# A change to a kernel

A Trainium2 kernel in raw Bass. Each change is traced through the code before it is run; then its result is given, and at the end why.

## The inputs

From the reference program:

~~~python
kernel_name = 'mk_gps_d2_gnn_r16_e6b60b'
~~~

The reference program's inputs, by name, type and shape:

~~~text
x: float32 [6250, 256]
src: int32 [100000]
dst: int32 [100000]
edge_attr_10: float32 [100000, 10]
edge_attr_4: float32 [100000, 4]
L0_gnn_W1: float32 [256, 1024]
L0_gnn_b1: float32 [1024]
L0_gnn_gamma: float32 [1024]
L0_gnn_beta: float32 [1024]
L0_gnn_W2: float32 [1024, 256]
L0_gnn_b2: float32 [256]
L0_mix_w_norm1: float32 [256]
L0_mix_w_qkv: float32 [256, 768]
L0_mix_w_out: float32 [256, 256]
L0_mix_b_out: float32 [256]
L0_mix_w_norm2: float32 [256]
L0_ffn_router_w1: float32 [256, 128]
L0_ffn_router_b1: float32 [128]
L0_ffn_router_w2: float32 [128, 6]
L0_ffn_router_b2: float32 [6]
L0_ffn_expert_w1: float32 [6, 256, 256]
L0_ffn_expert_b1: float32 [6, 256]
L0_ffn_expert_w2: float32 [6, 256, 256]
L0_ffn_expert_b2: float32 [6, 256]
L0_ffn_expert_w3: float32 [6, 256, 256]
L0_ffn_expert_b3: float32 [6, 256]
L1_gnn_w_00_0: float32 [64, 64]
L1_gnn_w_11_0: float32 [64, 64]
L1_gnn_w_01_1: float32 [64, 64]
L1_gnn_w_10_1: float32 [64, 64]
L1_gnn_fc_w1: float32 [10, 64]
L1_gnn_fc_w2: float32 [64, 1]
L1_mix_Wqkv: float32 [1536, 256]
L1_mix_Wout: float32 [256, 512]
L1_mix_bout: float32 [256]
L1_ffn_Wr: float32 [256, 8]
L1_ffn_br: float32 [8]
L1_ffn_W1: float32 [8, 256, 512]
L1_ffn_b1: float32 [8, 512]
L1_ffn_W2: float32 [8, 512, 256]
L1_ffn_b2: float32 [8, 256]
L1_ffn_gamma: float32 [256]
L1_ffn_beta: float32 [256]
~~~

## The kernel

This version passes the check below. Parts that the changes do not touch are left out, as marked.

~~~python
import math
from contextlib import ExitStack
import concourse.bass as bass
from concourse import mybir
F32 = mybir.dt.float32
I32 = mybir.dt.int32
U32 = mybir.dt.uint32
ALU = mybir.AluOpType
ACT = mybir.ActivationFunctionType
AX = mybir.AxisListType.X
ds = bass.ds
N, D, E = 6250, 256, 100000
P = 128
TN = 125
BN = 2 * TN
NB = N // BN
# ... lines 17 to 26 left out
HID = 1024
# ... lines 28 to 32 left out
MUL = 64
SPREAD = 4.0
SPAN = 2 * P * N / E * (1 + 4.5 / math.sqrt(2 * P))
JOB = 2 * P
CAP = 26 * JOB
NJ = (2 * N + NE0 * (JOB - 1)) // JOB
RW = 258
NPADS = NE0 + NJ - -(-2 * N // JOB)
ORDER5 = [NB - 2, NB - 1, *range(NB - 2)]
BATCHES = [*((b, b + 2) for b in range(0, NB - 3, 2)), *((b, b + 1) for b in range(NB - 3, NB))]
RING = 12
RB = 20
RING1 = RB * TN
RADIAL = 1.679177 / 8.0
class Steps:
    def __init__(self, sem, *names):
        self.sem, self.names, self.at = sem, names, 0
    def done(self, ins, name):
        assert self.names[self.at % len(self.names)] == name, (self.names, self.at, name)
        self.at += 1
        ins.then_inc(self.sem, 1)
    def wait(self, eng, i, name):
        value = i * len(self.names) + self.names.index(name) + 1
        if not isinstance(value, int) or value > 0:
            eng.wait_ge(self.sem, value)
class Landing:
    def __init__(self, sems, per=1):
        self.sems, self.per = sems, per
    def start(self, ins, u):
        ins.then_inc(self.sems[u], 16)
# ... lines 63 to 65 left out
    def wait(self, eng, u, h):
        value = 16 * self.per * (h + 1)
        if not isinstance(value, int) or value > 0:
            eng.wait_ge(self.sems[u], value)
def pipeline(eng, n, stages, unroll=2, loop=True):
    deepest = max(lag for _, lag in stages)
    steps = n + deepest
    first = deepest + unroll
    def one(s, k=None):
        for fn, lag in stages:
            i = s - lag
            if k is not None:
                fn(k * unroll + i, i % unroll, k + i // unroll)
            elif 0 <= i < n:
                fn(i, i % unroll, i // unroll)
    turns = max(0, (n - first) // unroll)
    if turns < 2 or not loop:
        first, turns = steps, 0
    for s in range(min(first, steps)):
        one(s)
    if turns:
        with eng.Fori(0, turns) as k:
            for u in range(unroll):
                one(first + u, k)
    for s in range(first + turns * unroll, steps):
        one(s)
def gps_kernel(nc, A, out):
    top = ExitStack()
    sem_names = iter(range(10000))
    def sem(name):
        return top.enter_context(nc.semaphore(f"{name}_{next(sem_names)}"))
# ... lines 97 to 99 left out
    class Phase:
# ... lines 101 to 108 left out
        def sb(self, name, shape, dt=F32):
            return self.ctx.enter_context(nc.sbuf_tensor(f"{self.name}_{name}", shape, dt))
# ... lines 111 to 113 left out
        def steps(self, name, *names):
            return Steps(self.sem(name), *names)
        def landing(self, name, slots, per=1):
            return Landing([self.sem(f"{name}{u}") for u in range(slots)], per)
    def sb(name, shape, dt=F32):
        return top.enter_context(nc.sbuf_tensor(name, shape, dt))
# ... lines 120 to 127 left out
    with top:
# ... lines 129 to 134 left out
        neg_half = sb("neg_half", [P, 16])
# ... lines 136 to 147 left out
        HC = HID // P
        gin_scale = layer0.enter_context(nc.sbuf_tensor("gin_scale", [P, HC], F32))
        gin_bias = layer0.enter_context(nc.sbuf_tensor("gin_bias", [P, HC], F32))
        hid = layer0.enter_context(nc.sbuf_tensor("gin_hid", [P, 2, HC, BN], F32))
# ... lines 152 to 160 left out
        z_d = scratch("z_d", (2 * N + NPADS * JOB, D))
# ... lines 162 to 175 left out
        with nc.Block() as block:
            @block.gpsimd
            def _(e):
# ... lines 179 to 182 left out
                e.memset(neg_half[:, :], -0.5).then_inc(s_const, 1)
# ... lines 184 to 187 left out
        def chained(e, ins, s, box):
            box[0] += 1
            ins.then_inc(s, 1)
# ... lines 191 to 207 left out
        MEETS = [(int(reach(k * P, -1)) // TN, min(int(reach(min(k * P + P, E) - 1, 1)), N - 1) // TN)
# ... lines 209 to 212 left out
        with Phase("p0") as ph:
# ... lines 214 to 230 left out
            pre = ph.sb("pre", [TN, 2, NT])
            rs = ph.sb("rs", [TN, 2, NT])
# ... lines 233 to 236 left out
            LT = 2 * LB
            x_in = ph.landing("xin", NB // LB, 2)
            xn_out = ph.sem("xn_out")
            pres = ph.steps("pres", "pre")
            root = ph.steps("root", "r0", "r1")
            shifted = ph.steps("shifted", "shift")
            normed = ph.steps("normed", *(str(t) for t in range(LT)))
            with nc.Block() as block:
# ... lines 245 to 279 left out
                def _(e):
# ... lines 281 to 284 left out
                    for tab, side in ((lo_t, 0), (hi_t, 1)):
                        k = 0
                        while k < NTILE:
                            run = next((q for q in range(k, NTILE) if MEETS[q][side] != MEETS[k][side]), NTILE)
                            ins = e.memset(tab[:, k:run], float((MEETS[k][side] + side) * TN))
                            k = run
                        ins.then_inc(s_tab, 1)
                    for w in sorted(set(WINS)):
                        g, n = WINS.index(w), WINS.count(w)
                        ins = e.memset(win_t[:, g:g + n], float(w))
                    ins.then_inc(s_tab, 1)
                    for b in range(NB // LB):
                        pres.wait(e, b, "pre")
                        at = slice(LT * b, LT * (b + 1))
                        for k in range(2):
                            root.done(e.tensor_tensor(rs[:, k, at], pre[:, k, at], neg_half[0:TN, 0:LT], ALU.pow), f"r{k}")
                @block.scalar
                def _(e):
                    for b in range(NB // LB):
                        shifted.wait(e, b, "shift")
                        at = slice(LT * b, LT * (b + 1))
                        for t in range(LT):
                            k = LT * b + t
                            normed.done(e.activation(xn[:, k, :], xin[:, k, :], ACT.Identity,
                                                     bias=shift[:, k:k + 1], scale=rs[:, 0, k:k + 1]), str(t))
                        normed.wait(e, b, str(LT - 1))
# ... lines 311 to 314 left out
                def _(e):
                    box = [0]
                    s_v = ph.sem("v")
                    def step(ins):
                        chained(e, ins, s_v, box)
                    def row_stats(b):
                        x_in.wait(e, b, 0)
                        for k in range(LT * b, LT * (b + 1)):
                            ins = e.bn_stats(st[:, k, :], xin[:, k, :])
                        step(ins)
                        for k in range(2 * LB * b, 2 * LB * (b + 1)):
                            ins = e.bn_aggr(mv[:, k, :], st[:, k, :])
                        step(ins)
                        at = slice(2 * LB * b, 2 * LB * (b + 1))
                        step(e.tensor_scalar(pre[:, 0, at], mv[:, at, 1], 1.0, LN_EPS, ALU.mult, ALU.add))
                        pres.done(e.tensor_scalar(pre[:, 1, at], mv[:, at, 1], 1.0 + 1e-6, 1e-6 * LN_EPS,
                                                  ALU.mult, ALU.add), "pre")
                    def shifts(b):
                        at = slice(2 * LB * b, 2 * LB * (b + 1))
                        root.wait(e, b, "r0")
                        shifted.done(e.scalar_tensor_tensor(shift[:, at], mv[:, at, 0], -1.0, rs[:, 0, at],
                                                            ALU.mult, ALU.mult), "shift")
                    def ratios(b):
                        at = slice(LT * b, LT * (b + 1))
                        root.wait(e, b, "r1")
                        step(e.tensor_tensor(ratio[:, at], rs[:, 0, at], rs[:, 1, at], ALU.mult))
                        step(e.tensor_tensor(ratio[:, at], ratio[:, at], pre[:, 0, at], ALU.mult))
# ... lines 342 to 503 left out
        with Phase("g1") as ph:
# ... lines 505 to 511 left out
            hst = ph.sb("hst", [P, HC, NB, 6])
            vecs = ph.sb("vecs", [P, 3, HC])
            hmv = ph.sb("hmv", [P, HC, 2])
            tmp = ph.sb("tmp", [P, 2, HC])
# ... lines 516 to 557 left out
            s_w, s_w1, s_c, s_z, s_d, s_v, s_bn, s_ws, s_set, s_var, s_inv, s_parts, s_wz, s_wm = (
# ... lines 559 to 570 left out
            stat = ph.steps("stat", "0", "1", "2", "3")
# ... lines 572 to 590 left out
            roots = ph.steps("roots", "root")
# ... lines 592 to 612 left out
            UPS = []
# ... lines 614 to 619 left out
            UPQ = [[u + 4 + (3 if i + 1 < NB else 1) * q for i, u in enumerate(UPS)] for q in range(4)]
# ... lines 621 to 632 left out
            with nc.Block() as block:
# ... lines 634 to 704 left out
                def _(e):
# ... lines 706 to 717 left out
                    def blocks(i):
# ... lines 719 to 721 left out
                        e.memset(wm[:, :, :], 0.0).then_inc(s_wz, 1)
                        e.memset(diag[:, :], 0.0).then_inc(s_d, 1)
                        e.wait_ge(s_d, 1)
                        for q in range(4):
                            qs = slice(q * HD0, (q + 1) * HD0)
                            e.memset(diag[qs, qs], 1.0).then_inc(s_d, 1)
                    timeline(LAST_STEP, (TILES, [(gather, 0)]), ([14], [(blank_rows, 0)]), ([30], [(blocks, 0)]))
                    e.wait_ge(s_var, 1)
                    e.tensor_tensor(tmp[:, 1, :], tmp[:, 0, :], neg_half[:, 0:HC], ALU.pow).then_inc(s_inv, 1)
                @block.scalar
                def _(e):
                    def copy_xr(i):
                        xturn.wait(e, i, "T")
                        proj.wait(e, i - 1, "q")
                        xcopy.done(e.activation(xrT[:, :, :], ps[:, 4, 0:2 * BN].rearrange("p (c n) -> p c n", c=DC),
                                                ACT.Copy), "T")
                    def acts_kv(t):
                        def stage(i):
                            proj.wait(e, i, f"kv{t}")
                            feat.wait(e, i - 1, "k")
                            acts.done(e.activation(ek[:, t, :], ps[0:TN, 6 + t, 0:D], ACT.Exp), f"ek{t}")
                            acts.done(e.activation(rk[:, t, :], ps[0:TN, 6 + t, 0:D], ACT.Relu), f"rk{t}")
                            kvs.wait(e, i - 1, "kv")
                            acts.done(e.activation(v1[:, t, :, 0:P], ps[0:TN, 6 + t, D:2 * D].rearrange("p (c n) -> p c n", c=DC),
                                                   ACT.Copy), f"v{t}")
                        return stage
# ... lines 748 to 753 left out
                    def square(i):
                        hsum.wait(e, i, "h")
                        sqs.wait(e, i - 1, "sq")
                        roots.wait(e, i - AR, "root")
                        sqs.done(e.activation(sq[:, :], hh[:, i % AR, :], ACT.Square,
                                              accum_out=ss[:, i % AR:i % AR + 1]), "sq")
                    def root(i):
# ... lines 761 to 764 left out
                        roots.done(e.activation(rr[:, i % AR:i % AR + 1], ss[:, i % AR:i % AR + 1], ACT.Sqrt,
                                                bias=eps[:, 0:1], scale=1.0 / D), "root")
# ... lines 767 to 771 left out
                    def zero(b):
                        formed.wait(e, (b - RB) // 2, "h")
                        pads = [ring[:, :, RING1:RING1 + WIN]] if b % RB == 0 else []
                        for part in (*pads, ring[:, :, cols(b)]):
                            ins = e.activation(part, iota[:, 0:1].unsqueeze(2).broadcast_to([P, DC, part.shape[2]]), ACT.Copy)
                        blank.done(ins, "zero")
                    def copy_up(q):
                        def stage(i):
                            up.wait(e, i, str(q))
                            stat.wait(e, i - 2, str(q))
                            h_out.wait(e, i % 2, i // 2 - 1)
                            upcopy.done(e.activation(hid[:, i % 2, 2 * q:2 * q + 2, :],
                                                     ps[:, 5 + (4 * i + q) % 2, 0:2 * BN].rearrange("p (k n) -> p k n", k=2),
                                                     ACT.Copy), str(q))
                        return stage
# ... lines 787 to 793 left out
                        silu.done(e.activation(hs[:, :, :], ps[:, 7, 0:UU * C1].rearrange("p (u c) -> p u c", u=UU),
                                               ACT.Silu, scale=K1 ** -0.5), "silu")
                    timeline(LAST_STEP,
                             (ZERO, [(zero, 0)]), (EDGE, [(do_silu, 7), (copy_emb, 3)]),
                             (QKV, [(acts_q, 20), (acts_kv(1), 17), (acts_kv(0), 15), (copy_xr, 10)]),
                             (ATT, [(one_plus, 26), (root, 20), (square, 17)]),
                             *((UPQ[q], [(copy_up(q), 2)]) for q in (3, 2, 1, 0)))
                @block.vector
                def _(e):
                    e.memset(kv_acc[:, :], 0.0).then_inc(s_set, 1)
                    e.wait_ge(s_set, 1)
                    def scale_weights(i):
                        e.wait_ge(s_w, 32)
                        for c in range(DC):
# ... lines 808 to 876 left out
                    def divide(i):
# ... lines 878 to 882 left out
                        zs.done(e.reciprocal(den[:, :, :], den[:, :, :]), "inv")
# ... lines 884 to 893 left out
                    def invert(i):
                        roots.wait(e, i, "root")
                        gate.wait(e, i - AR, "g")
                        inverse.done(e.reciprocal(rr[:, i % AR:i % AR + 1], rr[:, i % AR:i % AR + 1]), "inv")
# ... lines 898 to 921 left out
                    def stats(q):
                        def stage(i):
                            upcopy.wait(e, i, str(q))
                            for c in (2 * q, 2 * q + 1):
                                ins = e.bn_stats(hst[:, c, i, :], hid[:, i % 2, c, :])
                            stat.done(ins, str(q))
                        return stage
                    timeline(LAST_STEP,
                             (ADDS, [(accumulate, 0)]), (UPS, [(form_h, 1)]), (GROUPS, [(make_hot, 1)]),
                             ([4], [(scale_weights, 0)]), ([60], [(message_maps, 0)]),
                             (QKV, [(acc_kv, 25), (feat_q, 22), (feat_k, 19), (scale_x, 6)]),
                             (MIX, [(mix_copy, 3), (mix_turned, 1), (mix_parts, 0)]),
                             (ATT, [(finish, 29), (invert, 23), (add_h, 15), (divide, 10), (add_xb, 8)]),
                             *((UPQ[q], [(stats(q), 4)]) for q in (3, 2, 1, 0)),
                             (WTS, [(copy_weights, 3)]), (EDGE, [(radial, 9)]), ([EDGE[-1]], [(scale_chunk, 13)]))
                    stat.wait(e, NB - 1, "3")
                    e.wait_ge(s_wm, len(MAPS))
                    box = [0]
                    def step(ins):
                        chained(e, ins, s_v, box)
                    for c in range(HC):
                        ins = e.bn_aggr(hmv[:, c, :], hst[:, c, :, :].rearrange("p b k -> p (b k)"))
                        ins.then_inc(s_v, 1)
                    box[0] = HC
                    e.wait_ge(s_v, HC)
                    b1, gamma, beta = (vecs[:, k, :] for k in range(3))
                    e.tensor_scalar(tmp[:, 0, :], hmv[:, :, 1], 1.0, 1e-5, ALU.mult, ALU.add).then_inc(s_var, 1)
                    e.wait_ge(s_bn, 48)
                    e.wait_ge(s_inv, 1)
                    step(e.tensor_tensor(gin_scale[:, :], tmp[:, 1, :], gamma, ALU.mult))
                    step(e.tensor_tensor(hmv[:, :, 0], hmv[:, :, 0], gin_scale[:, :], ALU.mult))
                    step(e.tensor_tensor(gin_bias[:, :], beta, hmv[:, :, 0], ALU.subtract))
                @block.tensor
                def _(e):
                    def sums(g):
                        w = WINS[g]
                        landed.wait(e, g % GB, g // GB)
# ... lines 959 to 980 left out
                    def project_kv(t):
                        def stage(i):
                            xcopy.wait(e, i, "T")
                            acts.wait(e, i - 1, f"v{t}")
                            if i == 0:
                                e.wait_ge(s_ws, DC)
                            for c in range(DC):
                                mm = e.matmul(ps[0:TN, 6 + t, :], xrT[:, c, t * TN:(t + 1) * TN],
                                              wqkv[:, c, D:3 * D], start=(c == 0), stop=(c == DC - 1))
                            proj.done(mm, f"kv{t}")
                        return stage
# ... lines 992 to 1075 left out
                    def project_up(q):
                        def stage(i):
                            n = 4 * i + q
                            formed.wait(e, i, "h")
                            if n >= 2:
                                upcopy.wait(e, (n - 2) // 4, str((n - 2) % 4))
                            for k in range(2):
                                f = (2 * q + k) * P
                                for c in range(DC):
                                    mm = e.matmul(ps[:, 5 + n % 2, k * BN:(k + 1) * BN], w1[:, c, f:f + P],
                                                  hT[:, i % 2, c, :], start=(c == 0), stop=(c == DC - 1))
                            up.done(mm, str(q))
                        return stage
                    timeline(LAST_STEP,
# ... lines 1090 to 1092 left out
                             *((UPQ[q], [(project_up(q), 0)]) for q in (3, 2, 1, 0)), (UPS, [(turn_h, 0)]),
# ... lines 1094 to 1108 left out
        class RowNorm:
            def __init__(self, ph, name, writes, tiles=2, bufs=2, mv=None, rs=None):
# ... lines 1111 to 1113 left out
                self.pre = ph.sb(f"{name}_pre", [TN, bufs, tiles])
                self.rs = ph.sb(f"{name}_rs", [TN, bufs, tiles]) if rs is None else rs
                self.stats = ph.steps(f"{name}_stats", *(f"stats{t}" for t in range(tiles)), *(f"aggr{t}" for t in range(tiles)),
                                      "pre")
                self.root = ph.steps(f"{name}_root", "root")
                self.norm = ph.steps(f"{name}_norm", *writes)
                self.last = writes[-1]
            def row_stats(self, e, i, u, x):
                self.norm.wait(e, i - self.bufs, self.last)
                for t in range(self.tiles):
                    self.stats.done(e.bn_stats(self.st[:, u, t, :], x[:, t, :]), f"stats{t}")
                self.stats.wait(e, i, f"stats{self.tiles - 1}")
                e.sem_inc(s_held["DVE"], 1)
                for t in range(self.tiles):
                    self.stats.done(e.bn_aggr(self.mv[:, u, t, :], self.st[:, u, t, :]), f"aggr{t}")
                self.stats.wait(e, i, f"aggr{self.tiles - 1}")
                self.stats.done(e.tensor_scalar(self.pre[:, u, :], self.mv[:, u, :, 1], 1.0, LN_EPS,
                                                ALU.mult, ALU.add), "pre")
            def roots(self, e, i, u):
                self.stats.wait(e, i, "pre")
                self.root.done(e.tensor_tensor(self.rs[:, u, :], self.pre[:, u, :], neg_half[0:TN, 0:self.tiles],
                                               ALU.pow), "root")
            def scaled(self, e, u, t, dst, src):
                return e.tensor_scalar(dst, src, self.mv[:, u, t, 0:1], self.rs[:, u, t:t + 1],
# ... lines 1138 to 1162 left out
        with Phase("p5") as ph:
# ... lines 1164 to 1166 left out
            rows1 = ph.sb("rows1", [TN, 2 * RING, RW])
# ... lines 1168 to 1173 left out
            before = ph.sb("before", [TN, TN])
# ... lines 1175 to 1197 left out
            done = ph.sb("done", [P, NJ, NE0])
# ... lines 1199 to 1205 left out
            s_w, s_z, s_k, s_kv, s_v, s_tail = (ph.sem(n) for n in ("w", "z", "k", "kv", "v", "tail"))
            s_count, s_pad = ph.sem("count"), ph.sem("pad")
            h_in, xp_in = ph.landing("h", 2), ph.landing("xp", 2)
            sent = ph.landing("sent", RING, 4)
            relu = ph.steps("relu", *(str(c) for c in range(HC)))
            down = ph.steps("down", "rows")
            sums1 = ph.steps("sums", "b2", "x1")
            ln = RowNorm(ph, "ln", ("f0", "f1"))
# ... lines 1214 to 1225 left out
            MARKS = [POS[hi - 1] for lo, hi in BATCHES]
            def at_batch(fn):
                return lambda b: fn(b, 2 * ORDER5[BATCHES[b][0]], 2 * ORDER5[BATCHES[b][1] - 1] + 2)
            SEND, due = {}, 0
            for b, (lo, hi) in enumerate(BATCHES):
# ... lines 1231 to 1235 left out
            def ring(i):
                return 2 * (i % RING)
# ... lines 1238 to 1246 left out
            def at_of(b):
                return 2 * BATCHES[b][0]
            with nc.Block() as block:
                @block.sync
                def _(e):
# ... lines 1252 to 1269 left out
                            h_in.start(e.dma_start(hid[:, slot(i), :, :].rearrange("p c n -> p (c n)"),
                                                   h1_d[ds(ORDER5[i], 1), :, :].rearrange("b p n -> (b p) n")), slot(i))
                        sums1.wait(e, i - 2, "x1")
                        xp_in.start(e.dma_start(xp[:, i % 2, :, :], rows_of(xp_d, ORDER5[i])), i % 2)
                    e.wait_ge(s_tail, 1)
                    pad_tails(e, range(0, NE0, 2))
                    e.wait_ge(s_pad, 32 * NPADS)
                @block.scalar
                def _(e):
                    def bn_relu(half):
                        def stage(i):
                            if i >= 2:
                                h_in.wait(e, slot(i), (i - 2) // 2)
                            for c in range(HC // 2 * half, HC // 2 * (half + 1)):
                                relu.done(e.activation(hid[:, slot(i), c, :], hid[:, slot(i), c, :], ACT.Relu,
                                                       bias=gin_bias[:, c:c + 1], scale=gin_scale[:, c:c + 1]), str(c))
                        return stage
                    def copy(i):
# ... lines 1288 to 1304 left out
                    timeline(LAST_STEP, (MARKS, [(at_batch(exp_gap), 17), (at_batch(exp_logits), 13)]),
                             (POS, [(router_relu, 10), (copy, 9), (bn_relu(0), 0), (bn_relu(1), 1)]))
# ... lines 1307 to 1310 left out
                def _(e):
                    e.wait_ge(s_w2, 16)
                    def rows(t, half):
                        def stage(i):
                            if t == half == 0:
                                sums1.wait(e, i - 2, "b2")
                            for c in range(HC // 2 * half, HC // 2 * (half + 1)):
                                if t == 0:
                                    relu.wait(e, i, str(c))
                                mm = e.matmul(ps[0:TN, i % 2, t * D:(t + 1) * D], hid[:, slot(i), c, t * TN:(t + 1) * TN],
                                              w2[:, c, :], start=(c == 0), stop=(c == HC - 1))
                            if t == half == 1:
                                down.done(mm, "rows")
                        return stage
                    def turned(i):
                        ln.norm.wait(e, i, "f1")
# ... lines 1327 to 1365 left out
                def _(e):
# ... lines 1367 to 1376 left out
                    def scatter(q):
                        i, t, k = q // 4, q // 2 % 2, q % 2
                        b = next(n for n, (lo, hi) in enumerate(BATCHES) if lo <= i < hi)
                        placed.wait(e, b, "slots")
                        e.sem_inc(s_held["Pool"], 1)
                        at = 2 * ORDER5[i] + t
                        sent.start(e.indirect_dma_start(
                            jobs_d, bass.IndirectOffsetOnAxis(ap=slots[:, k, at:at + 1], axis=0),
                            rows1[:, ring(i) + t, :], None), i % RING)
                    timeline(LAST_STEP, (POS, [(lambda i: ln.roots(e, i, i % 2), 6)]), (list(SEND), [(scatter, 0)]))
                    for r in range(RING):
                        sent.wait(e, r, (NB - 1 - r) // RING)
                @block.vector
                def _(e):
                    box = [0]
                    def step(ins):
                        chained(e, ins, s_v, box)
                    def wide(x, n):
                        return x.unsqueeze(2).broadcast_to([TN, n, NE0])
# ... lines 1396 to 1403 left out
                    def x1_of(i):
# ... lines 1405 to 1416 left out
                        ln.row_stats(e, i, u, x1)
                    def f1_of(i):
                        ln.root.wait(e, i, "root")
                        turn.wait(e, i - RING, "turn")
                        sent.wait(e, i % RING, i // RING - 1)
                        for t in range(2):
                            ln.norm.done(ln.scaled(e, i % 2, t, rows1[:, ring(i) + t, 0:D], x1s[:, 2 * ORDER5[i] + t, :]), f"f{t}")
# ... lines 1424 to 1430 left out
                    def shift(b, lo, hi):
                        kept.wait(e, BATCHES[b][1] - 1, "logits")
# ... lines 1433 to 1443 left out
                    def choose_first(b, lo, hi):
# ... lines 1445 to 1447 left out
                        step(e.reciprocal(big[:, at], big[:, at]))
                        step(e.tensor_tensor(prob[:, at, :], lg[:, at, :], wide(big[:, at], n), ALU.mult))
                        pick(0, at, n, meta[:, at, 1])
                        r = ring(BATCHES[b][0])
# ... lines 1452 to 1454 left out
                    def choose_second(b, lo, hi):
# ... lines 1456 to 1459 left out
                        for t in range(n):
                            k = at_of(b) + t
                            ins = e.tensor_tensor(sofar[:, k + 1, :], sofar[:, k, :], taken[:, lo + t, :], ALU.add)
                            if t + 1 < n:
                                step(ins)
                        marked.done(ins, "sofar")
                        marked.wait(e, b, "sofar")
                    def place_rows(b, lo, hi):
# ... lines 1468 to 1478 left out
                        step(e.reciprocal(gates[:, at, 0], big[:, at]))
# ... lines 1480 to 1508 left out
        with Phase("p6") as ph:
            WB, XB, YB, ZB = 3, 4, 4, 3
# ... lines 1511 to 1515 left out
            yj = ph.sb("yj", [P, YB, 2, D])
            goes = ph.sb("goes", [P, YB, 2])
            to = ph.sb("to", [P, YB, 2], I32)
# ... lines 1519 to 1523 left out
            y_out = ph.landing("yj", YB, 2)
# ... lines 1525 to 1531 left out
            up = [ph.steps(n, "mm") for n in ("a", "b", "c")]
            act = [ph.steps(n, "c0", "c1") for n in ("ra", "rb")]
            ysum = ph.steps("ysum", "y")
            mixed = ph.steps("mixed", "a0", "a1", "b0", "b1")
            ln = RowNorm(ph, "ln", ("s0", "v0", "s1", "v1"), bufs=NB, mv=xm_mv, rs=xm_rs)
            shift = ph.sb("shift", [TN, ZB, 2])
            shifted = ph.steps("shifted", "shift")
            mturn = ph.steps("mturn", "turn")
            mcopied = ph.steps("mcopied", "T")
            def section(u, k):
                return wj[:, u, k * WSEC:(k + 1) * WSEC].rearrange("p (c n) -> p c n", c=DC)
            with nc.Block() as block:
                @block.sync
                def _(e):
                    def load(j, u, h):
# ... lines 1547 to 1551 left out
                    pipeline(e, NJ, [(load, 0)], loop=False)
                    for u in range(YB):
                        y_out.wait(e, u, (NJ - 1 - u) // YB)
# ... lines 1555 to 1558 left out
                    def store(i, u, h):
                        ln.norm.wait(e, i, "v1")
                        m_out.start_rows(e, rows_of(xm_d[0:N, :], i), xm[:, i % ZB, :, :], i % ZB)
                    pipeline(e, NB, [(load_z, 0), (store, ZB - 1)], loop=False)
# ... lines 1563 to 1565 left out
                def _(e):
# ... lines 1567 to 1571 left out
                    def relu(k, hk):
                        def stage(j, u, h):
                            up[k].wait(e, j, "mm")
                            up[k + 1].wait(e, j - 2, "mm")
                            for c in range(DC):
                                at = BSEC + k * DC + c
                                act[k].done(e.activation(hk[:, u, c, :], ps[:, 2 * k + u, c * JOB:(c + 1) * JOB],
                                                         ACT.Relu, bias=wj[:, j % WB, at:at + 1]), f"c{c}")
                        return stage
                    pipeline(e, NJ, [(relu(1, h2), 2), (relu(0, h1), 1), (copy_x, 0)], loop=False)
                    def normed(i, u, h):
# ... lines 1583 to 1586 left out
                        for t in range(2):
                            for name, to, x in (("s", xm[:, r, t, 0:MUL], acc[:, r, t, 0:MUL]),
                                                ("v", xm[:, r, t, MUL:D].rearrange("p (m i) -> p i m", m=3),
                                                 acc[:, r, t, MUL:D].rearrange("p (i m) -> p i m", m=3))):
                                ln.norm.done(e.activation(to, x, ACT.Identity, bias=shift[:, r, t:t + 1],
                                                          scale=ln.rs[:, i, t:t + 1]), f"{name}{t}")
                    def copy(i, u, h):
                        mturn.wait(e, i, "turn")
                        t_out.wait(e, i % ZB, i // ZB - 1)
                        mcopied.done(e.activation(xmT[:, i % ZB, :], ps[:, 6 + u, 0:2 * BN], ACT.Copy), "T")
                        mcopied.wait(e, i, "T")
                        t_out.start(e.dma_start(xmT_d[ds(i, 1), :, :].rearrange("b p n -> (b p) n"),
                                                xmT[:, i % ZB, :]), i % ZB)
                    pipeline(e, NB, [(copy, 1), (normed, 0)], loop=False)
                    for u in range(ZB):
                        t_out.wait(e, u, (NB - 1 - u) // ZB)
                @block.tensor
                def _(e):
                    def turn_x(j, u, h):
                        x_in.wait(e, j % XB, j // XB)
                        copied.wait(e, j - 1, "x")
# ... lines 1608 to 1612 left out
                    def layer(k, src):
                        def stage(j, u, h):
                            if k == 0:
                                weights.wait(e, j, "w")
                                copied.wait(e, j, "x")
                            else:
                                act[k - 1].wait(e, j, "c1")
                            act[k].wait(e, j - 2, "c1")
                            w = section(j % WB, k)
                            for o in range(DC):
                                for c in range(DC):
                                    mm = e.matmul(ps[:, 2 * k + u, o * JOB:(o + 1) * JOB], w[:, c, o * P:(o + 1) * P],
                                                  src[:, u, c, :], start=(c == 0), stop=(c == DC - 1))
                            up[k].done(mm, "mm")
                        return stage
# ... lines 1628 to 1636 left out
                    pipeline(e, NJ, [(layer_c, 3), (layer(1, h1), 2), (layer(0, xT), 1), (turn_x, 0)], loop=False)
                    def turned(i, u, h):
                        ln.norm.wait(e, i, "v1")
# ... lines 1640 to 1648 left out
                    pipeline(e, NB, [(turned, 0)], loop=False)
                @block.gpsimd
                def _(e):
                    def send(j, u, h):
                        ysum.wait(e, j, "y")
                        ids.wait(e, j, "to")
                        e.sem_inc(s_held["Pool"], 1)
# ... lines 1656 to 1662 stand in the diff
                def _(e):
                    e.wait_ge(s_w6, 16 * NLOAD6)
                    def prepare(j, u, h):
                        up[2].wait(e, j - WB, "mm")
                        x = e.value_load(job_expert[0:1, j:j + 1], min_val=0, max_val=NE0 - 1)
                        weights.done(e.tensor_copy(wj[:, j % WB, :],
                                                   wall[:, ds(x, 1), :].rearrange("p e w -> p (e w)")), "w")
                    def address(j, u, h):
                        x_in.wait(e, j % XB, j // XB)
                        y_out.wait(e, j % YB, j // YB - 1)
                        ids.done(e.tensor_scalar(goes[:, j % YB, :], xr[:, j % XB, :, D + 1], job_rank[:, j:j + 1], float(N),
                                                 ALU.not_equal, ALU.mult), "goes")
                        ids.wait(e, j, "goes")
                        ids.done(e.tensor_tensor(to[:, j % YB, :], goes[:, j % YB, :], xr[:, j % XB, :, D], ALU.add), "to")
                    def add_b3(j, u, h):
                        up[2].wait(e, j, "mm")
                        y_out.wait(e, j % YB, j // YB - 1)
                        ysum.done(e.tensor_tensor(yj[:, j % YB, :, :], ps[:, 4 + u, :].rearrange("p (t f) -> p t f", t=2),
                                                  wj[:, j % WB, 3 * WSEC:BSEC].unsqueeze(1).broadcast_to([P, 2, D]),
                                                  ALU.add), "y")
                    pipeline(e, NJ, [(add_b3, 3), (address, 1), (prepare, 0)], loop=False)
                    def mix(i, u, h):
                        r = i % ZB
                        z_in.wait(e, r, i // ZB)
                        ln.norm.wait(e, i - ZB, "v1")
# ... lines 1688 to 1690 left out
                                    mixed.wait(e, i, f"a{t}")
                                mixed.done(e.scalar_tensor_tensor(
                                    acc[:, r, t, :], z[:, r, k, t, :], gates[:, 2 * i + t, k:k + 1],
                                    acc[:, r, t, :] if k else x1s[:, 2 * i + t, :], ALU.mult, ALU.add), f"{name}{t}")
                        mixed.wait(e, i, "b1")
                        ln.row_stats(e, i, i, acc[:, r, :, :])
                    def shift_of(i, u, h):
                        ln.root.wait(e, i, "root")
                        ln.norm.wait(e, i - ZB, "v1")
                        shifted.done(e.scalar_tensor_tensor(shift[:, i % ZB, :], ln.mv[:, i, :, 0], -1.0, ln.rs[:, i, :],
                                                            ALU.mult, ALU.mult), "shift")
                    pipeline(e, NB, [(shift_of, 1), (mix, 0)], loop=False)
        layer0.close()
        SL, WK, IC = 7, 4 * WIN, H1 * HD1 // P
# ... lines 1705 to 1873 left out
        with Phase("g2") as ph:
            GB, HR, LEAD, FIRST = 13, 7, 5, 0
            XI, XB, XR, FR = 5, 4, 8, 4
# ... lines 1877 to 1899 left out
            rs = ph.sb("rs", [TN, 2, H1])
# ... lines 1901 to 1934 left out
            squares = ph.steps("squares", "k", "raw", "v", "copy")
            sizes = ph.steps("sizes", "sum", "mean", "prod")
            kroot = ph.steps("kroot", "root")
# ... lines 1938 to 1947 left out
            ln = RowNorm(ph, "ln", ("f",), tiles=1, bufs=XR)
# ... lines 1949 to 1981 left out
            with nc.Block() as block:
                @block.sync
                def _(e):
# ... lines 1985 to 2017 left out
                    def store_f3(i):
                        ln.norm.wait(e, i, "f")
# ... lines 2020 to 2031 left out
                def _(e):
# ... lines 2033 to 2046 left out
                    def roots(i):
                        ln.stats.wait(e, 2 * i + 1, "pre")
                        at = slice(2 * i % XR, 2 * i % XR + 2)
                        ln.root.done(e.tensor_tensor(ln.rs[:, at, 0], ln.pre[:, at, 0], neg_half[0:TN, 0:2], ALU.pow), "root")
                    timeline(LAST_STEP, (GROUPS, [(gather, 0)]), ([FIRST + 8], [(mask, 0)]), (PAIRS, [(roots, 15)]))
                @block.scalar
                def _(e):
                    def zero(b):
# ... lines 2055 to 2057 left out
                        for part in (*pads, to):
                            ins = e.activation(part, iota[:, 0:1].unsqueeze(2).broadcast_to([P, SL, part.shape[2]]), ACT.Copy)
                        blank.done(ins, "zero")
                    def square(i):
                        sizes.wait(e, i - 1, "sum")
                        dots.wait(e, i - 2, "dots")
                        for q, bank, to, name, copy in ((0, KB, k1, "k", "raw"), (H1, V, v1, "v", "copy")):
# ... lines 2065 to 2067 left out
                            squares.done(e.activation(to[:, i % 2, :], ps[0:TN, bank, :], ACT.Copy), copy)
                    def roots(i):
                        sizes.wait(e, i, "prod")
                        kn.wait(e, i - 2, "k")
                        kroot.done(e.activation(rs[:, i % 2, :], pr[:, i % 2, :], ACT.Sqrt), "root")
                    def copy(i):
# ... lines 2074 to 2078 left out
                    def weigh(g):
# ... lines 2080 to 2084 left out
                        for m in range(4):
                            ins = e.activation(hotw[:, u, 1, m * w:(m + 1) * w], hot[:, u, 1, 0:w], ACT.Copy,
                                               scale=chunk(n)[:, k, m:m + 1])
                        ready1.done(ins, "hotw")
# ... lines 2089 to 2098 left out
                    timeline(LAST_STEP, (GROUPS, [(weigh, 3)]), (RAD, [(do_silu, 7), (copy_emb, 3)]), (ZERO, [(zero, 0)]),
                             (KV, [(square, 5), (roots, 8)]), (F3, [(copy, 2)]))
                @block.vector
                def _(e):
# ... lines 2103 to 2150 left out
                        added.done(e.tensor_tensor(to, to, sums_of(bank_of(g)[0], w, bank_of(g)[1]), ALU.add), "add")
# ... lines 2152 to 2156 left out
                    def size(i):
                        u = i % 2
                        squares.wait(e, i, "v")
                        kroot.wait(e, i - 2, "root")
# ... lines 2161 to 2165 left out
                    def scale_k(i):
                        u = i % 2
                        kroot.wait(e, i, "root")
                        inverse.done(e.reciprocal(rs[:, u, :], rs[:, u, :]), "inv")
# ... lines 2170 to 2172 left out
                        kn.done(e.tensor_tensor(heads, heads,
                                                rs[:, u, :].unsqueeze(2).broadcast_to([TN, H1, HD1]), ALU.mult), "k")
# ... lines 2175 to 2182 left out
                    def mix_outer(i):
                        e.wait_ge(s_m, 2)
                        for c in range(DC):
                            at = ps[:, 3, c * D:(c + 1) * D]
                            e.tensor_copy(mix1[:, c, 0:MUL], at[:, 0:MUL])
                            ins = e.tensor_copy(by_part(mix1[:, c, MUL:D]), by_vector(at[:, MUL:D]))
                        ins.then_inc(s_f, 1)
                    def add_bias(i):
                        if i == 0:
# ... lines 2192 to 2194 left out
                            e.reciprocal(deviation[:, :], xm_root).then_inc(s_b, 1)
# ... lines 2196 to 2200 left out
                    def x3_of(i):
# ... lines 2202 to 2210 left out
                        ln.row_stats(e, i, r, x3[:, r:r + 1, :])
                    def f3_of(i):
                        ln.root.wait(e, i // 2, "root")
                        turn.wait(e, i - FR, "turn")
                        f_out.wait(e, i % FR, i // FR - 1)
                        ln.norm.done(ln.scaled(e, i % XR, 0, f3[:, i % FR, :], x3[:, i % XR, :]), "f")
# ... lines 2217 to 2222 left out
                def _(e):
# ... lines 2224 to 2248 left out
                    def project(i):
# ... lines 2250 to 2252 left out
                        for bank, name, at in ((KB, "k", 0), (V, "v", INNER)):
                            squares.wait(e, i - 1, "raw" if name == "k" else "copy")
# ... lines 2255 to 2258 left out
                    def products(i):
                        kn.wait(e, i, "k")
                        squares.wait(e, i, "copy")
# ... lines 2262 to 2294 left out
                    def turned(i):
                        ln.norm.wait(e, i, "f")
# ... lines 2297 to 2304 left out
        with Phase("p11") as ph:
# ... lines 2306 to 2310 left out
            gamma = ph.sb("gamma", [TN, D])
# ... lines 2312 to 2330 left out
            s_in, s_w, s_v, s_e, s_pe, s_sel = (router.sem(n) for n in ("in", "w", "v", "e", "pe", "sel"))
            CAPACITY = -(-N * 5 // (4 * NE1))
            with nc.Block() as block:
                @block.sync
                def _(e):
                    for dst, src in ((fsum[:, :, :].rearrange("p c n -> p (c n)"), fsum_d),
                                     (wr[:, :, :], chunked(A["L1_ffn_Wr"])),
                                     (br[:, :], A["L1_ffn_br"].rearrange("(a n) -> a n", a=1)),
                                     (gamma[:, :], A["L1_ffn_gamma"].partition_broadcast(TN)),
# ... lines 2340 to 2375 left out
                def _(e):
                    box = [0]
                    def step(ins):
                        chained(e, ins, s_v, box)
                    def softmax(k):
# ... lines 2381 to 2385 left out
                        step(e.reciprocal(one[:, :], one[:, :]))
# ... lines 2387 to 2396 left out
                    step(e.reciprocal(lg[:, :], lg[:, :]))
# ... lines 2398 to 2408 left out
                    step(e.reciprocal(gate[:, 0:1], one[:, :]))
# ... lines 2410 to 2434 left out
            ln = RowNorm(ph, "ln", ("n0", "n1"))
            fin = ph.steps("fin", "beta", "gamma", "out")
            with nc.Block() as block:
                @block.sync
                def _(e):
# ... lines 2440 to 2450 left out
                    pipeline(e, NB, [(load_columns, 0), (store, 2), (load_rows, 0)])
# ... lines 2452 to 2454 left out
                def _(e):
# ... lines 2456 to 2475 left out
                    pipeline(e, NB, [(layer_down, 1), (layer_up, 0)])
                @block.scalar
                def _(e):
                    def gelu(i, u, h):
                        down.wait(e, i - 2, "rows")
                        for q in range(FC):
                            up.wait(e, i, BANKS[q])
                            for m in range(2):
                                k, f = divmod(2 * q + m, FC)
                                ins = e.activation(hid[:, u, k, f, :], ps[:, q, m * BN:(m + 1) * BN], ACT.Gelu,
                                                   bias=b1[:, k, f:f + 1])
                            act.done(ins, BANKS[q])
                    pipeline(e, NB, [(gelu, 0)])
                @block.gpsimd
                def _(e):
                    pipeline(e, NB, [(lambda i, u, h: ln.roots(e, i, u), 0)])
                @block.vector
                def _(e):
                    def both(x):
                        return x[:, :].unsqueeze(1).broadcast_to([TN, 2, D])
                    def residual(i, u, h):
                        f_in.wait(e, u, h)
                        ln.norm.wait(e, i - 2, "n1")
# ... lines 2499 to 2504 left out
                        ln.row_stats(e, i, u, z[:, u, :, :])
                    def finish(i, u, h):
                        x_in.wait(e, u, h)
                        y_out.wait(e, u, h - 1)
                        ln.root.wait(e, i, "root")
                        for t in range(2):
                            ln.norm.done(ln.scaled(e, u, t, z[:, u, t, :], z[:, u, t, :]), f"n{t}")
                        fin.done(e.tensor_tensor(y[:, u, :, :], x3[:, u, :, :], both(beta), ALU.add), "beta")
                        ln.norm.wait(e, i, "n1")
                        fin.done(e.tensor_tensor(z[:, u, :, :], z[:, u, :, :], both(gamma), ALU.mult), "gamma")
                        fin.wait(e, i, "gamma")
                        fin.done(e.tensor_tensor(y[:, u, :, :], y[:, u, :, :], z[:, u, :, :], ALU.add), "out")
                    pipeline(e, NB, [(finish, 1), (residual, 0)])
# ... lines 2518 to 2541 left out
~~~

## The check

Each version is built for the chip and then run in the instruction-level simulator with its race detector on. The run must end, and the outputs must be finite and agree with the reference within bounds. A version can fail by a data race, a semaphore race, a deadlock, NaN or inf, wrong values, a read of memory that it has not written, or a refusal by the build. The simulator fills memory that was never written with NaN and refuses most reads of bytes that still belong to an earlier tile. The race detector takes semaphore waits and drains, with what follows from them, as order. Queue order serves between TensorE's matmuls and transposes, except in the row-tile case below; on another engine it does not order a compute instruction's write after an earlier compute instruction's read, whatever the distance. It also counts as data races, when nothing orders them, two engines on one PSUM bank and 32-partition quadrant, reads included; two matmuls from different row tiles of one tiling mode into one bank and quadrant; and two Pool instructions in which different Q7 cores both read or both write the same 16 partitions, the cores being counted from each operand's start partition. A wait on an engine's compute instruction covers its earlier compute instructions. Most reads of SBUF or PSUM bytes last written under another tensor's name are refused, padding included.

## Change 1, to the kernel above

~~~diff
--- before.py
+++ after.py
@@ -1656,7 +1656,7 @@
                         for t in range(2):
                             y_out.start(e.indirect_dma_start(
                                 z_d, bass.IndirectOffsetOnAxis(ap=to[:, j % YB, t:t + 1], axis=0),
-                                yj[:, j % YB, t, :], None), j % YB)
+                                yj[:, j % YB, t, :], None, compute_op=ALU.add), j % YB)
                     pipeline(e, NJ, [(send, 0)], loop=False)
                     pipeline(e, NB, [(lambda i, u, h: ln.roots(e, i, i), 0)], loop=False)
                 @block.vector
~~~

### Trace

1. The diff has one hunk, in `send` on the Pool queue of phase p6. The `indirect_dma_start` that writes rows of `yj[:, j % YB, t, :]` into `z_d` gains `compute_op=ALU.add`. It touches DRAM `z_d` (shape `(2 * N + NPADS * JOB, D)`), the SBUF operands `yj` and `to`, and the landing semaphores `y_out`. Shapes, indices, slots and increments are unchanged.

2. Legality. Does the engine allow an add during a DMA? The DMA is issued from `e` under `@block.gpsimd`, so its descriptors are software-generated. The Trainium skill's page on DMA bandwidth and descriptors ties accumulate during DMA to GpSimd, and it also speaks of indirect scatters with accumulate-add. `yj` is F32 by the default of `sb`. The dtype line of `z_d` is left out, but no cast was needed on the plain path that passes. Nothing printed points to a refusal by the build.

3. Semaphores. `y_out = ph.landing("yj", YB, 2)` has YB = 4 and per = 2. For j = 0, t = 0 and 1 each add 16 to slot 0, giving 32. `add_b3` for j = 4 waits `y_out.wait(e, 0, 0)`, which is 16*2*1 = 32. A middle job j = 6 is on slot 2, second use, and brings it to 64; j = 10 waits for 64. The tail waits `(NJ - 1 - u) // YB` per slot. The adds still end with one completion increment each, so no count moves and no deadlock follows.

4. SBUF sources. `send` runs `ysum.wait(e, j, "y")` and `ids.wait(e, j, "to")` first. `yj` is written by `add_b3` and `to` by `address`, both before those increments. Reuse of `yj` or `to` in a slot waits on `y_out`. Source reads are the same as before.

5. Does the new read of the destination race with another scatter? Several jobs can be in flight, up to four slots with two DMAs each. An accumulate reads its row and writes it later, so two DMAs that share a row would lose an addition. The row is `to = goes + xr[..., D]`, where `goes` is N or 0 by `ALU.not_equal` against `job_rank`. Thus a token's two choices go to two different rows, n and N + n. Extra rows `NPADS * JOB` exist for the padding entries; how their ids are made is left out. The plain writes of the same rows were also unordered among themselves, so the collision set gains a read but no new pair of rows. With distinct rows no shared bytes arise.

6. What is in `z_d` before the first add? For j = 0, t = 0 the DMA reads `z_d[to[p,0], :]` on 128 rows, adds `yj[:, 0, 0, :]`, and writes the sum. With a plain copy the prior content was irrelevant; now it is an operand. The definition is `z_d = scratch("z_d", ...)`, DRAM scratch. Printed lines naming `z_d` are this definition and this scatter. Candidates for clearing it: `pad_tails` in p5 and `blank_rows` in g1. Their bodies are left out. The scatter covers one row per token and choice: 2N rows by N tokens and two choices, with `NJ = (2 * N + NE0 * (JOB - 1)) // JOB` jobs, enough for every expert's rounded-up count. The plain path therefore needs no clearing, and no printed line supplies one.

7. Follow the value. Unwritten memory is NaN in the simulator, and NaN + y = NaN, so the first job's rows stay NaN after landing. `load_z` then reads such rows under `z_in`. If such rows got as far as `mix`, it would read `z[:, r, k, t, :]` through `scalar_tensor_tensor` with `gates` by `ALU.mult` and add `x1s`, so `acc` would be NaN. `ln.row_stats(e, i, i, acc[:, r, :, :])` would take it into `mv` and `pre`, and `xm` would follow. The same would hold for every i from 0 to NB - 1 = 24, both tiles, both k.

8. Is it a refused read rather than NaN? The bytes belong to `z_d` itself, not to an earlier tile, and never-written memory is filled with NaN. The first symptom should be NaN.

9. Weighing. Semaphores, slots and row uniqueness hold. The destination read of uninitialised `z_d` depends on no schedule and poisons the rows that `mix` consumes. The remaining doubt is a clearing of `z_d` in an unseen line, or a classification as an unwritten read. The forecast is failure with NaN.

Verdict before the run: it produces NaN or inf (chance of passing: 5 in 100).

### Result

The version produced NaN or inf.

~~~text
NonfiniteError: z_d has 57344 nan elements, 100%
~~~

## Trying a fix

Steps 6 and 7 found it: the added `compute_op=ALU.add` makes `z_d` an operand, and the message reports 57344 NaN elements, 100%, in `z_d`. The repair zeroes all `2 * N + NPADS * JOB` rows, padding included, ordered before the first scatter.

~~~diff
--- before.py
+++ after.py
@@ -1523,4 +1523,5 @@
             x_in = ph.landing("xj", XB)
             y_out = ph.landing("yj", YB, 2)
+            s_blank, s_clear = ph.sem("blank"), ph.sem("clear")
             z_in = ph.landing("z", ZB, 4)
             m_out = ph.landing("mo", ZB, 2)
@@ -1550,4 +1551,11 @@
                         x_in.start(e.dma_start(xr[:, j % XB, :, :],
                                                jobs_d[ds(at, JOB), :].rearrange("(t p) f -> p t f", t=2)), j % XB)
+                    e.wait_ge(s_blank, 1)
+                    for b in range(2 * NB):
+                        e.dma_start(z_d[b * BN:(b + 1) * BN, :].rearrange("(p t) d -> p t d", t=2),
+                                    yj[0:TN, 0, :, :]).then_inc(s_clear, 16)
+                    for b in range(NPADS):
+                        e.dma_start(z_d[2 * N + b * JOB:2 * N + (b + 1) * JOB, :].rearrange("(p t) d -> p t d", t=2),
+                                    yj[:, 0, :, :]).then_inc(s_clear, 16)
                     pipeline(e, NJ, [(load, 0)], loop=False)
                     for u in range(YB):
@@ -1662,5 +1670,7 @@
                 @block.vector
                 def _(e):
+                    e.memset(yj[:, 0, :, :], 0.0).then_inc(s_blank, 1)
                     e.wait_ge(s_w6, 16 * NLOAD6)
+                    e.wait_ge(s_clear, 16 * (2 * NB + NPADS))
                     def prepare(j, u, h):
                         up[2].wait(e, j - WB, "mm")
~~~

The fills write 2 * NB blocks of BN rows and NPADS blocks of JOB rows, exactly the height of `z_d`. The Vector queue waits for them all before `add_b3`, and `send` waits on `ysum`, so every accumulate follows its zeros and slot 0 of `yj` is not overwritten early. No tile is added. Two more semaphores, an unseen dtype of `z_d` and unseen padding ids are the remaining risks; they look small. Chance of passing: 82 in 100.

The patched version passed the check.

The pass confirms that zeroing `z_d` before the first scatter cures the fault and keeps the add; the patched version was not run on a chip. The fills cover 2 * 25 * 250 = 12500 rows plus `NPADS * JOB`. The wait on `s_clear` also holds back `prepare` and `address`, more order than `add_b3` needs, so their overlap with the fills is given up. Whether the padding rows needed zeros was not tested alone. The patch zeroes every row before the first scatter; the rows that `mix` consumes need only be zero before the first add into each.

## Why change 1 failed

The deciding rule is from the Trainium skill's page on DMA bandwidth and descriptors: an accumulating DMA reads its destination and writes it later. The simulator's NaN fill, stated in the check, does the rest. Before the change, the plain scatter protected these lines by overwriting each row.

A chip's result could be wrong too: by the same page the result includes the initial value, and nothing printed in the failing version makes that zero. The chip values are not run.

The trace in hindsight. The forecast was right. Step 6 decided it, and the patched version bears it out, since it keeps the add and supplies the zeros.

Recounted: two DMAs bring a slot to 32, j = 6 brings slot 2 to 64, and j = 10 waits for 64; NB - 1 = 6250 / 250 - 1 = 24. At D = 256 the 57344 elements are 224 rows, neither all of `z_d` nor the 128 rows of one scatter; which access they count is not shown. So the message does not tell whether they are the unwritten contents themselves or sums made from them.

Step 6 left open a clearing in `pad_tails` or `blank_rows`; the NaN in `z_d` shows that the reported rows had none. The result also settles step 8's question and step 9's doubt: NaN was reported, not a refused read.

Step 5 rests on the left-out making of padding ids. Step 7's spread through `load_z` and `mix` is not shown, since the report names only `z_d`.

To carry over. When a plain DMA scatter becomes an accumulating one, look for what gives each destination row its initial value before the first add into that row. A buffer that was safe because it was overwritten is not safe as an operand until it holds that value.
